# A change to a kernel

A Trainium2 kernel in raw Bass. Each change is traced through the code before it is run; then its result is given, and at the end why.

## The inputs

From the reference program:

~~~python
kernel_name = 'mk_metaformer_d1_conv_nhwc256_r4_55d271'
~~~

The reference program's inputs, by name, type and shape:

~~~text
x: float32 [1, 16, 128, 64]
L0_conv_ln_g: float32 [64]
L0_conv_ln_b: float32 [64]
L0_conv_Wq: float32 [64, 128]
L0_conv_Wkv: float32 [64, 256]
L0_conv_Wg: float32 [64, 128]
L0_conv_bg: float32 [128]
L0_conv_Wo: float32 [128, 64]
L0_conv_bo: float32 [64]
L0_ffn_Wr: float32 [64, 8]
L0_ffn_br: float32 [8]
L0_ffn_W1: float32 [8, 64, 128]
L0_ffn_b1: float32 [8, 128]
L0_ffn_W2: float32 [8, 128, 64]
L0_ffn_b2: float32 [8, 64]
L0_ffn_gamma: float32 [64]
L0_ffn_beta: float32 [64]
~~~

## The kernel

This version passes the check below. Parts that the changes do not touch are left out, as marked.

~~~python
from contextlib import ExitStack
import concourse.bass as bass
from concourse import mybir
F32 = mybir.dt.float32
F16 = mybir.dt.float16
U32 = mybir.dt.uint32
ALU = mybir.AluOpType
ACT = mybir.ActivationFunctionType
AX = mybir.AxisListType.X
ROWS, TOK, DIM = 16, 128, 64
HEADS, HD = 8, 16
INNER = HEADS * HD
EXPERTS, HID = 8, 128
TOKENS = ROWS * TOK
CHUNK = 4
CHUNKS = ROWS // CHUNK
EPS_OUTER, EPS_LN = 1e-6, 1e-5
CAPACITY = float(-(-TOKENS * 5 // (4 * EXPERTS)))
WSCALE = 64.0
SLOT, STACK = HD, 4 * HD
SHIFT = 3 * HD
QK = HEADS * STACK
K_AT = QK + SLOT
VCOLS = 32
GATED_AT = 4
FILL_1, FILL_2 = 7, 3
def metaformer_kernel(nc, x, ln_g, ln_b, Wq, Wkv, Wg, bg, Wo, bo, Wr, br, W1, b1, W2, b2, gamma, beta, out):
    x_d = x.rearrange("a s p d -> p (a s) d")
    out_d = out.rearrange("a s p d -> p (a s) d")
    ctx = ExitStack()
    with ctx:
        def sb(name, shape, dt=F32):
            return ctx.enter_context(nc.sbuf_tensor(name, shape, dt))
        def sem(name):
            return ctx.enter_context(nc.semaphore(name))
        x_all = sb("x_all", [TOK, ROWS, DIM])
        w_in = sb("w_in", [2 * DIM, 4 * INNER])
        w1_in = sb("w1_in", [2 * DIM, EXPERTS, HID])
        w2_in = sb("w2_in", [HID, EXPERTS, DIM])
        wo = sb("wo", [INNER, DIM])
        wr = sb("wr", [DIM, EXPERTS])
        br_row = sb("br_row", [1, EXPERTS])
        b1_t = sb("b1_t", [HID, EXPERTS])
        b2_b = sb("b2_b", [TOK, EXPERTS, DIM])
# ... lines 45 to 72 left out
        th = sb("th", [TOK, 4, INNER])
        prob = sb("prob", [TOK, 2, 2, 4, TOK])
        u_sb = sb("u_sb", [128, 2, 2, TOK])
        rden = sb("rden", [TOK, 4, HEADS])
# ... lines 77 to 108 left out
        mv3 = sb("mv3", [TOK, ROWS, 2])
        rstd3 = sb("rstd3", [TOK, ROWS])
        zc = sb("zc", [TOK, ROWS, DIM])
        zn = sb("zn", [TOK, ROWS, DIM])
        zg = sb("zg", [TOK, ROWS, DIM])
        res = sb("res", [TOK, ROWS, DIM])
        bank = [ctx.enter_context(nc.psum_tensor(f"bank{i}", [128, 512], F32)) for i in range(8)]
# ... lines 116 to 120 left out
        s1_p = [bank[B_S1 + a][:, :].rearrange("q (p k) -> q p k", p=4) for a in range(2)]
        s2_p = [bank[B_S2 + a][:, :].rearrange("k (p q) -> k p q", p=4) for a in range(2)]
        u_p = bank[B_U][:, 0:2 * TOK].rearrange("c (a q) -> c a q", a=2)
        ut_p = bank[B_UT][:, 0:2 * TOK].rearrange("q (h c) -> q h c", h=HEADS)
        y_p = bank[B_U][:, 2 * TOK:2 * TOK + DIM]
        x_tp_p = bank[B_U][:, 0:256].bitcast(F16).rearrange("c (s t) -> c s t", s=CHUNK)
        tn_tp_p = [bank[B_S1 + c][:, 0:256].bitcast(F16).rearrange("c (s t) -> c s t", s=CHUNK)
                   for c in range(CHUNKS)]
        mean_p = bank[B_TQK][0:DIM, 0:1]
        logits_p = bank[B_PROJ][0:1, 0:EXPERTS]
        shares_p = bank[7][:, 0:2]
        z_p = [bank[c][:, 0:CHUNK * DIM].rearrange("t (s d) -> t s d", s=CHUNK) for c in range(CHUNKS)]
        ld = {n: sem(f"loaded_{n}") for n in ("x0", "x1", "x2", "x3", "w", "lng", "lnb", "bo", "bg", "wo",
                                              "w1", "w2", "b1", "b2", "wr", "br", "gamma", "beta")}
# ... lines 135 to 141 left out
        mv_ok, rstd_ok, scaled_ok, xn_ok = sem("mv_ok"), sem("rstd_ok"), sem("scaled_ok"), sem("xn_ok")
        x_hi_ok, x_split_ok, x_tp, x_t_ok = sem("x_hi_ok"), sem("x_split_ok"), sem("x_tp"), sem("x_t_ok")
        x_bo_ok = sem("x_bo_ok")
        stats2_ok, mv2_ok, rstd2_ok, tn_ok = sem("stats2_ok"), sem("mv2_ok"), sem("rstd2_ok"), sem("tn_ok")
# ... lines 146 to 148 left out
        split_ok, gate_ok, tanh_done = sem("split_ok"), sem("gate_ok"), sem("tanh_done")
        tqk_done, tqk_copied = sem("tqk_done"), sem("tqk_copied")
        s1_done = [sem("s1_even_done"), sem("s1_odd_done")]
        max_done = [sem("max_even_done"), sem("max_odd_done")]
        tq2_done, tq2_copied = sem("tq2_done"), sem("tq2_copied")
        s2_done = [sem("s2_even_done"), sem("s2_odd_done")]
        exp_done = [sem("exp_even_done"), sem("exp_odd_done")]
        pv_done, u_copied, ut_done, ut_read = sem("pv_done"), sem("u_copied"), sem("ut_done"), sem("ut_read")
        og_ok, ogt_done, ogt_copied = sem("og_ok"), sem("ogt_done"), sem("ogt_copied")
        wo_done, t_ok = sem("wo_done"), sem("t_ok")
        mean_done, mean_ok, logits_done = sem("mean_done"), sem("mean_ok"), sem("logits_done")
        r_max, r_exp, top_i_ok = sem("r_max"), sem("r_exp"), sem("top_i_ok")
        shares_ok, shares_done, shares_b_ok = sem("shares_ok"), sem("shares_done"), sem("shares_b_ok")
        w1_sel_ok, b1_sel_ok, w2_sel_ok = sem("w1_sel_ok"), sem("b1_sel_ok"), sem("w2_sel_ok")
        fc1_done, gelu_done, fc2_done = sem("fc1_done"), sem("gelu_done"), sem("fc2_done")
        tn_b2_ok, t_beta_ok = sem("tn_b2_ok"), sem("t_beta_ok")
        z_ok, mv3_ok, rstd3_ok, zg_ok, zn_ok = sem("z_ok"), sem("mv3_ok"), sem("rstd3_ok"), sem("zg_ok"), sem("zn_ok")
        stats3_ok, zc_ok = sem("stats3_ok"), sem("zc_ok")
        res_ok = [sem(f"res{c}_ok") for c in range(CHUNKS)]
        stored = sem("stored")
        block = ctx.enter_context(nc.Block())
        WIDE = [TOK, CHUNK, DIM]
        def pipeline(order, at):
            for t in range(ROWS + max(d for d, _ in order)):
                if t in at:
                    at[t]()
                for distance, stage in order:
                    if 0 <= t - distance < ROWS:
                        stage(t - distance)
        def stack_slots(b, q_slot, k_slot):
            first = q_slot * SLOT
            apart = K_AT + (k_slot - q_slot) * SLOT
            v = stack[:, b, first:first + 2 * apart].rearrange("t (a c) -> t a c", a=2)
            return v[:, :, 0:QK].rearrange("t a (h c) -> t a h c", c=STACK)[:, :, :, 0:SLOT]
        def pair(b, which, p):
            first = which * K_AT + 2 * STACK * p
            return stack[:, b, first:first + 2 * STACK]
        @block.sync
        def _(sp):
            def twice(w):
                return w.unsqueeze(0).broadcast_to([2] + list(w.shape))
            def load_x(c):
                r = slice(c * CHUNK, (c + 1) * CHUNK)
                sp.dma_start(x_all[:, r, :], x_d[:, r, :]).then_inc(ld[f"x{c}"], 16)
            load_x(0)
            for dst, src in ((w_in[:, 0:INNER], Wq), (w_in[:, INNER:2 * INNER], Wkv[:, 0:INNER]),
                             (w_in[:, 2 * INNER:3 * INNER], Wg), (w_in[:, 3 * INNER:4 * INNER], Wkv[:, INNER:2 * INNER])):
                sp.dma_start(dst, twice(src)).then_inc(ld["w"], 16)
            load_x(1)
            load_x(2)
            load_x(3)
            sp.dma_start(wo[:, :], Wo).then_inc(ld["wo"], 16)
            for half in range(2):
                rows = slice(half * DIM, (half + 1) * DIM)
                sp.dma_start(w1_in[rows, :, :], W1.rearrange("e d f -> d e f")).then_inc(ld["w1"], 16)
            sp.dma_start(wr[:, :], Wr).then_inc(ld["wr"], 16)
            sp.dma_start(br_row[0:1, :], br.rearrange("(a e) -> a e", a=1)).then_inc(ld["br"], 16)
            sp.dma_start(w2_in[:, :, :], W2.rearrange("e f d -> f e d")).then_inc(ld["w2"], 16)
            sp.dma_start(b1_t[:, :], b1).then_inc(ld["b1"], 16)
            sp.dma_start(b2_b[:, :, :], b2.unsqueeze(0).broadcast_to([TOK, EXPERTS, DIM])).then_inc(ld["b2"], 16)
            for c in range(CHUNKS - 1):
                r = slice(c * CHUNK, (c + 1) * CHUNK)
                sp.wait_ge(res_ok[c], 1)
                sp.dma_start(out_d[:, r, :], res[:, r, :]).then_inc(stored, 16)
            sp.wait_ge(stored, 16 * CHUNKS)
        @block.scalar
        def _(act):
            act.wait_ge(consts, 2)
            nc.scalar.activation(table_warm[:, :], neg_half[:, 0:1], ACT.Exp)
            def bcast(v):
                return v.rearrange("(a d) -> a d", a=1).broadcast_to([TOK, v.shape[0]])
            for name, dst, src in (("lng", lng_b, ln_g), ("lnb", lnb_b, ln_b), ("bg", bg_b, bg), ("bo", bo_b, bo),
                                   ("gamma", gamma_b, gamma), ("beta", beta_b, beta)):
                act.dma_start(dst[:, :], bcast(src)).then_inc(ld[name], 16)
            def high_x(c):
                r = slice(c * CHUNK, (c + 1) * CHUNK)
                act.wait_ge(xn_ok, c + 1)
                nc.scalar.activation(x_split[:, r, 0, :], xn[:, r, :], ACT.Copy).then_inc(x_hi_ok, 1)
            def copy_x_t(c):
                act.wait_ge(x_tp, c + 1)
                nc.scalar.activation(x_t[:, c * CHUNK:(c + 1) * CHUNK, :], x_tp_p, ACT.Copy).then_inc(x_t_ok, 1)
            def projections(s):
                b = s % 4
                act.wait_ge(proj_done, s + 1)
                if s >= 4:
                    act.wait_ge(split_ok, s - 3)
                    act.wait_ge(gate_ok, s - 3)
                    act.wait_ge(tq2_done, s - 3)
                qk = proj_p[:, 0:2 * INNER].rearrange("t (a h c) -> t a h c", a=2, h=HEADS)
                nc.scalar.activation(stack_slots(b, 0, 0), qk, ACT.Copy, scale=1 / WSCALE)
                nc.scalar.activation(qkg[:, b, :], proj_p[:, 0:3 * INNER], ACT.Copy,
                                     scale=1 / WSCALE).then_inc(qkg_ok, 1)
                nc.scalar.activation(stack_slots(b, 1, 2), qk, ACT.Copy, scale=1 / WSCALE)
                if s >= 4:
                    act.wait_ge(pv_done, s - 3)
                nc.scalar.activation(v_aug[:, b, :, 0:HD],
                                     proj_p[:, 3 * INNER:4 * INNER].rearrange("t (h c) -> t h c", h=HEADS),
                                     ACT.Copy, scale=1 / WSCALE).then_inc(proj_copied, 1)
            def gates(s):
                b = s % 4
                act.wait_ge(gate_ok, s + 1)
                if s >= 4:
                    act.wait_ge(ut_read, s - 3)
                nc.scalar.activation(th[:, b, :], gate[:, b, :], ACT.Tanh, scale=0.5).then_inc(tanh_done, 1)
            def probabilities(s):
                b = s % 2
                for a in range(2):
                    act.wait_ge(s2_done[a], s + 1)
                    if s >= 2:
                        act.wait_ge(pv_done, s - 1)
                    nc.scalar.activation(prob[:, b, a], s2_p[a], ACT.Exp, scale=HD ** -0.5).then_inc(exp_done[a], 1)
            def outputs(s):
                b = s % 2
                act.wait_ge(pv_done, s + 1)
                if s >= 2:
                    act.wait_ge(ut_done, s - 1)
                nc.scalar.activation(u_sb[:, b], u_p, ACT.Copy).then_inc(u_copied, 1)
            def gated(s):
                b = s % 2
                act.wait_ge(ogt_done, s + 1)
                if s >= 2:
                    act.wait_ge(wo_done, s - 1)
                nc.scalar.activation(og_t[:, b, :], ogt_p, ACT.Copy).then_inc(ogt_copied, 1)
            def high_w1():
                act.wait_ge(ld["w1"], 32)
                for e in range(0, EXPERTS, 4):
                    nc.scalar.activation(w1_split[:, 0, e:e + 4], w1_in[:, e:e + 4, :], ACT.Copy,
                                         scale=WSCALE).then_inc(w1_hi_ok, 1)
            def high_t(c):
                r = slice(c * CHUNK, (c + 1) * CHUNK)
                act.wait_ge(tn_ok, c + 1)
                nc.scalar.activation(tn_split[:, r, 0, :], tn[:, r, :], ACT.Copy).then_inc(tn_hi_ok, 1)
            def copy_tn_t(c):
                act.wait_ge(tn_tp, c + 1)
                nc.scalar.activation(tn_t[:, c * CHUNK:(c + 1) * CHUNK, :], tn_tp_p[c], ACT.Copy).then_inc(tn_t_ok, 1)
            act.wait_ge(ld["w"], 4 * 16)
            nc.scalar.activation(w_hi[:, :], w_in[:, :], ACT.Copy, scale=WSCALE).then_inc(w_hi_ok, 1)
            high_x(0)
            copy_x_t(0)
            pipeline([(0, projections), (3, outputs), (4, gated), (2, probabilities), (1, gates)],
                     {1: lambda: high_x(1), 2: lambda: (copy_x_t(1), high_x(2)), 3: lambda: (copy_x_t(2), high_x(3)),
                      4: lambda: copy_x_t(3), 6: high_w1, 13: lambda: high_t(0), 17: lambda: high_t(1),
                      })
            copy_tn_t(0)
            copy_tn_t(1)
            high_t(2)
            def exponentials(n, src, width):
                act.wait_ge(r_max, n + 1)
                nc.scalar.activation(soft[0:1, n, 0:width], src, ACT.Exp, bias=soft_max[0:1, n:n + 1],
                                     accum_out=soft_sum[0:1, n:n + 1]).then_inc(r_exp, 1)
            high_t(3)
            exponentials(0, logits_p, EXPERTS)
            copy_tn_t(2)
            exponentials(1, capped[0:1, :], EXPERTS)
            copy_tn_t(3)
            exponentials(2, top_v[0:1, 0:2], 2)
            nc.scalar.activation(table_warm[:, :], neg_half[:, 0:1], ACT.Gelu)
            act.wait_ge(b1_sel_ok, 2)
            for c in range(CHUNKS):
                for j in range(2):
                    n = 2 * c + j
                    act.wait_ge(fc1_done, n + 1)
                    nc.scalar.activation(hid[:, j, c * 512:(c + 1) * 512], bank[n][:, :], ACT.Gelu,
                                         bias=b1_sel[:, j:j + 1], scale=1 / WSCALE).then_inc(gelu_done, 1)
            r = slice((CHUNKS - 1) * CHUNK, ROWS)
            act.wait_ge(res_ok[CHUNKS - 1], 1)
            act.dma_start(out_d[:, r, :], res[:, r, :]).then_inc(stored, 16)
        @block.vector
        def _(dve):
            order = [0]
            def then_next(instruction):
                order[0] += 1
                instruction.then_inc(dve_order, 1)
                dve.wait_ge(dve_order, order[0])
            nc.vector.memset(ones[:, :], 1.0).then_inc(consts, 1)
            nc.vector.memset(neg_half[:, :], -0.5).then_inc(consts, 1)
            def moments(c, src, stats, mv_, mv_sem):
                rows = range(c * CHUNK, (c + 1) * CHUNK)
                for s in rows:
                    last = nc.vector.bn_stats(stats[:, s, :], src[:, s, :])
                then_next(last)
                for s in rows:
                    last = nc.vector.bn_aggr(mv_[:, s, :], stats[:, s, :])
                last.then_inc(mv_sem, 1)
            def centered(c, src, mv_, mv_sem, dst):
                r = slice(c * CHUNK, (c + 1) * CHUNK)
                dve.wait_ge(mv_sem, c + 1)
                then_next(nc.vector.tensor_tensor(dst[:, r, :], src[:, r, :], mv_[:, r, 0:1].broadcast_to(WIDE), ALU.subtract))
            def scaled(c, rstd_, rstd_sem, dst):
                r = slice(c * CHUNK, (c + 1) * CHUNK)
                dve.wait_ge(rstd_sem, c + 1)
                return nc.vector.tensor_tensor(dst[:, r, :], dst[:, r, :], rstd_[:, r].unsqueeze(2).broadcast_to(WIDE), ALU.mult)
            def norm_x(c):
                centered(c, x_all, mv, mv_ok, xn)
                scaled(c, rstd, rstd_ok, xn).then_inc(scaled_ok, 1)
            def low_x(c):
                r = slice(c * CHUNK, (c + 1) * CHUNK)
                dve.wait_ge(x_hi_ok, c + 1)
                nc.vector.tensor_tensor(x_split[:, r, 1, :], xn[:, r, :], x_split[:, r, 0, :], ALU.subtract).then_inc(x_split_ok, 1)
            def copy_stacks(s):
                b = s % 2
                dve.wait_ge(tqk_done, s + 1)
                if s >= 2:
                    for a in range(2):
                        dve.wait_ge(s2_done[a], s - 1)
                nc.vector.tensor_copy(qk_t[:, b], tqk_p).then_inc(tqk_copied, 1)
            def maxima(s):
                b = s % 4
                for a in range(2):
                    dve.wait_ge(s1_done[a], s + 1)
                    q = stack[:, b, 0:QK].rearrange("t (p a c) -> t p a c", p=4, a=2)
                    nc.vector.tensor_reduce(q[:, :, a, SHIFT], s1_p[a], AX, ALU.max, negate=True).then_inc(max_done[a], 1)
            def copy_q(s):
                b = s % 2
                dve.wait_ge(tq2_done, s + 1)
                if s >= 2:
                    for a in range(2):
                        dve.wait_ge(s2_done[a], s - 1)
                nc.vector.tensor_copy(q2_t[:, b], tq2_p).then_inc(tq2_copied, 1)
            def gate_outputs(s):
                b = s % 4
                dve.wait_ge(ut_done, s + 1)
                dve.wait_ge(tanh_done, s + 1)
                if s >= 4:
                    dve.wait_ge(og_ok, s - 3)
                nc.vector.reciprocal(rden[:, b, :], ut_p[:, :, HD])
                nc.vector.scalar_tensor_tensor(out=og1[:, b, :].rearrange("t (h c) -> t h c", h=HEADS),
                                               in0=th[:, b, :].rearrange("t (h c) -> t h c", h=HEADS), scalar=1.0,
                                               in1=ut_p[:, :, 0:HD], op0=ALU.add, op1=ALU.mult).then_inc(ut_read, 1)
            def residual(s):
                dve.wait_ge(wo_done, s + 1)
                dve.wait_ge(x_bo_ok, s // CHUNK + 1)
                nc.vector.tensor_tensor(t_all[:, s, :], y_p, x_bo[:, s, :], ALU.add).then_inc(t_ok, 1)
            def row_stats(s):
                dve.wait_ge(t_ok, s + 1)
                nc.vector.bn_stats(stats2[:, s, :], t_all[:, s, :]).then_inc(stats2_ok, 1)
            def row_moments(s):
                dve.wait_ge(stats2_ok, s + 1)
                nc.vector.bn_aggr(mv2[:, s, :], stats2[:, s, :]).then_inc(mv2_ok, 1)
            def norm_t(c):
                r = slice(c * CHUNK, (c + 1) * CHUNK)
                dve.wait_ge(mv2_ok, (c + 1) * CHUNK)
                nc.vector.tensor_tensor(tc[:, r, :], t_all[:, r, :], mv2[:, r, 0:1].broadcast_to(WIDE),
                                        ALU.subtract).then_inc(tc_ok, 1)
                dve.wait_ge(tc_ok, c + 1)
                dve.wait_ge(rstd2_ok, c + 1)
                nc.vector.tensor_tensor(tn[:, r, :], tc[:, r, :], rstd2[:, r].unsqueeze(2).broadcast_to(WIDE),
                                        ALU.mult).then_inc(tn_ok, 1)
            def low_w1():
                for e in range(0, EXPERTS, 4):
                    dve.wait_ge(w1_hi_ok, e // 4 + 1)
                    nc.vector.scalar_tensor_tensor(out=w1_split[:, 1, e:e + 4], in0=w1_in[:, e:e + 4, :], scalar=WSCALE,
                                                   in1=w1_split[:, 0, e:e + 4], op0=ALU.mult,
                                                   op1=ALU.subtract).then_inc(w1_split_ok, 1)
# ... lines 403 to 405 left out
            then_next(scaled(0, rstd, rstd_ok, xn))
            first = xn[:, 0:CHUNK, :]
            dve.wait_ge(ld["lng"], 16)
            then_next(nc.vector.tensor_tensor(first, first, lng_b[:, :].unsqueeze(1).broadcast_to(WIDE), ALU.mult))
            dve.wait_ge(ld["lnb"], 16)
            nc.vector.tensor_tensor(first, first, lnb_b[:, :].unsqueeze(1).broadcast_to(WIDE), ALU.add).then_inc(xn_ok, 1)
            low_x(0)
            dve.wait_ge(w_hi_ok, 1)
            nc.vector.scalar_tensor_tensor(out=w_lo[:, :], in0=w_in[:, :], scalar=WSCALE, in1=w_hi[:, :],
                                           op0=ALU.mult, op1=ALU.subtract).then_inc(w_lo_ok, 1)
            for c in range(1, CHUNKS):
                dve.wait_ge(ld[f"x{c}"], 16)
                moments(c, x_all, stats, mv, mv_ok)
            norm_x(1)
            dve.wait_ge(buffers_ok, 1)
            pipeline([(1, maxima), (3, gate_outputs), (5, residual), (6, row_stats), (7, row_moments),
                      (0, copy_stacks), (1, copy_q)],
                     {1: lambda: (low_x(1), norm_x(2)), 2: lambda: (low_x(2), norm_x(3)), 3: lambda: low_x(3),
                      7: low_w1, 12: lambda: norm_t(0), 16: lambda: norm_t(1)})
            norm_t(2)
            norm_t(3)
            dve.wait_ge(mean_done, 1)
            nc.vector.tensor_scalar(mean_col[:, :], mean_p, 1.0 / TOKENS, None, ALU.mult).then_inc(mean_ok, 1)
            dve.wait_ge(logits_done, 1)
            nc.vector.tensor_reduce(soft_max[0:1, 0:1], logits_p, AX, ALU.max, negate=True).then_inc(r_max, 1)
            dve.wait_ge(r_exp, 1)
            then_next(nc.vector.reciprocal(soft_inv[0:1, 0:1], soft_sum[0:1, 0:1]))
            then_next(nc.vector.tensor_scalar(capped[0:1, :], soft[0:1, 0, :], soft_inv[0:1, 0:1], CAPACITY / TOKENS,
                                              ALU.mult, ALU.min))
            nc.vector.tensor_reduce(soft_max[0:1, 1:2], capped[0:1, :], AX, ALU.max, negate=True).then_inc(r_max, 1)
            dve.wait_ge(r_exp, 2)
            then_next(nc.vector.reciprocal(soft_inv[0:1, 1:2], soft_sum[0:1, 1:2]))
            then_next(nc.vector.tensor_scalar(weights[0:1, :], soft[0:1, 1, :], soft_inv[0:1, 1:2], None, ALU.mult))
            then_next(nc.vector.max(top_v[0:1, :], weights[0:1, :]))
            nc.vector.tensor_scalar(soft_max[0:1, 2:3], top_v[0:1, 0:1], -1.0, None, ALU.mult).then_inc(r_max, 1)
            nc.vector.max_index(top_i[0:1, :], top_v[0:1, :], weights[0:1, :]).then_inc(top_i_ok, 1)
# ... lines 442 to 457 left out
            def add_z(c):
                r = slice(c * CHUNK, (c + 1) * CHUNK)
                dve.wait_ge(fc2_done, c + 1)
                dve.wait_ge(tn_b2_ok, c + 1)
                nc.vector.tensor_tensor(z[:, r, :], z_p[c], tn_b2[:, r, :], ALU.add).then_inc(z_ok, 1)
            def stats_z(c):
                dve.wait_ge(z_ok, c + 1)
                for s in range(c * CHUNK, (c + 1) * CHUNK):
                    last = nc.vector.bn_stats(stats3[:, s, :], z[:, s, :])
                last.then_inc(stats3_ok, 1)
            def moments_z(c):
                dve.wait_ge(stats3_ok, c + 1)
                for s in range(c * CHUNK, (c + 1) * CHUNK):
                    last = nc.vector.bn_aggr(mv3[:, s, :], stats3[:, s, :])
                last.then_inc(mv3_ok, 1)
            def center_z(c):
                r = slice(c * CHUNK, (c + 1) * CHUNK)
                dve.wait_ge(mv3_ok, c + 1)
                nc.vector.tensor_tensor(zc[:, r, :], z[:, r, :], mv3[:, r, 0:1].broadcast_to(WIDE), ALU.subtract).then_inc(zc_ok, 1)
            def weight_z(c):
                r = slice(c * CHUNK, (c + 1) * CHUNK)
                dve.wait_ge(zc_ok, c + 1)
                dve.wait_ge(ld["gamma"], 16)
                nc.vector.tensor_tensor(zg[:, r, :], zc[:, r, :], gamma_b[:, :].unsqueeze(1).broadcast_to(WIDE),
                                        ALU.mult).then_inc(zg_ok, 1)
            def scale_z(c):
                r = slice(c * CHUNK, (c + 1) * CHUNK)
                dve.wait_ge(rstd3_ok, c + 1)
                dve.wait_ge(zg_ok, c + 1)
                nc.vector.tensor_tensor(zn[:, r, :], zg[:, r, :], rstd3[:, r].unsqueeze(2).broadcast_to(WIDE),
                                        ALU.mult).then_inc(zn_ok, 1)
            for c in range(CHUNKS):
                add_z(c)
                if c > 0:
                    weight_z(c - 1)
                stats_z(c)
                if c > 0:
                    scale_z(c - 1)
                moments_z(c)
                center_z(c)
            c = CHUNKS - 2
            r = slice(c * CHUNK, (c + 1) * CHUNK)
            dve.wait_ge(t_beta_ok, CHUNKS)
            dve.wait_ge(zn_ok, c + 1)
            nc.vector.tensor_tensor(res[:, r, :], zn[:, r, :], t_beta[:, r, :], ALU.add).then_inc(res_ok[c], 1)
            c = CHUNKS - 1
            weight_z(c)
            dve.wait_ge(rstd3_ok, c + 1)
            dve.wait_ge(zg_ok, c + 1)
            for s in range(c * CHUNK, ROWS):
                last = nc.vector.scalar_tensor_tensor(out=res[:, s, :], in0=zg[:, s, :], scalar=rstd3[:, s:s + 1],
                                                      in1=t_beta[:, s, :], op0=ALU.mult, op1=ALU.add)
            last.then_inc(res_ok[c], 1)
        @block.gpsimd
        def _(pool):
            order = [0]
            def then_next(instruction):
                order[0] += 1
                instruction.then_inc(pool_order, 1)
                pool.wait_ge(pool_order, order[0])
            def power(c, mv_, rstd_, scale, eps, rstd_sem):
                r = slice(c * CHUNK, (c + 1) * CHUNK)
                then_next(nc.gpsimd.tensor_scalar(rstd_[:, r], mv_[:, r, 1], scale, eps, ALU.mult, ALU.add))
                nc.gpsimd.tensor_tensor(rstd_[:, r], rstd_[:, r], neg_half[:, r], ALU.pow).then_inc(rstd_sem, 1)
            def power_x(c):
                pool.wait_ge(mv_ok, c + 1)
                power(c, mv, rstd, 1.0 + EPS_LN, EPS_LN * EPS_OUTER, rstd_ok)
            def weight_x(c):
                r = slice(c * CHUNK, (c + 1) * CHUNK)
                pool.wait_ge(scaled_ok, c)
                pool.wait_ge(ld["lng"], 16)
                then_next(nc.gpsimd.tensor_tensor(xn[:, r, :], xn[:, r, :], lng_b[:, :].unsqueeze(1).broadcast_to(WIDE), ALU.mult))
                pool.wait_ge(ld["lnb"], 16)
                nc.gpsimd.tensor_tensor(xn[:, r, :], xn[:, r, :], lnb_b[:, :].unsqueeze(1).broadcast_to(WIDE),
                                        ALU.add).then_inc(xn_ok, 1)
            def add_bo(c):
                r = slice(c * CHUNK, (c + 1) * CHUNK)
                pool.wait_ge(ld[f"x{c}"], 16)
                pool.wait_ge(ld["bo"], 16)
                nc.gpsimd.tensor_tensor(x_bo[:, r, :], x_all[:, r, :], bo_b[:, :].unsqueeze(1).broadcast_to(WIDE),
                                        ALU.add).then_inc(x_bo_ok, 1)
            def power_t(c):
                pool.wait_ge(mv2_ok, (c + 1) * CHUNK)
                power(c, mv2, rstd2, 1.0, EPS_LN, rstd2_ok)
            def low_t(c):
                r = slice(c * CHUNK, (c + 1) * CHUNK)
                pool.wait_ge(tn_ok, c + 1)
                pool.wait_ge(tn_hi_ok, c + 1)
                nc.gpsimd.tensor_tensor(tn_split[:, r, 1, :], tn[:, r, :], tn_split[:, r, 0, :], ALU.subtract).then_inc(tn_split_ok, 1)
            def add_beta(c):
                r = slice(c * CHUNK, (c + 1) * CHUNK)
                pool.wait_ge(ld["beta"], 16)
                pool.wait_ge(t_ok, (c + 1) * CHUNK)
                nc.gpsimd.tensor_tensor(t_beta[:, r, :], t_all[:, r, :], beta_b[:, :].unsqueeze(1).broadcast_to(WIDE),
                                        ALU.add).then_inc(t_beta_ok, 1)
            def gate_input(s):
                b = s % 4
                pool.wait_ge(qkg_ok, s + 1)
                if s >= 4:
                    pool.wait_ge(tanh_done, s - 3)
                nc.gpsimd.tensor_tensor(gate[:, b, :], qkg[:, b, 2 * INNER:3 * INNER], bg_b[:, :], ALU.add).then_inc(gate_ok, 1)
            def low(s):
                b = s % 4
                pool.wait_ge(qkg_ok, s + 1)
                nc.gpsimd.tensor_tensor(stack_slots(b, 2, 1),
                                        qkg[:, b, 0:2 * INNER].rearrange("t (a h c) -> t a h c", a=2, h=HEADS),
                                        stack_slots(b, 0, 0), ALU.subtract).then_inc(split_ok, 1)
            def divide(s):
                b = s % 4
                pool.wait_ge(ut_read, s + 1)
                if s >= 4:
                    pool.wait_ge(ogt_done, s - 3)
                nc.gpsimd.tensor_tensor(og[:, b, :].rearrange("t (h c) -> t h c", h=HEADS),
                                        og1[:, b, :].rearrange("t (h c) -> t h c", h=HEADS),
                                        rden[:, b, :].unsqueeze(2).broadcast_to([TOK, HEADS, HD]),
                                        ALU.mult).then_inc(og_ok, 1)
            pool.wait_ge(consts, 2)
            nc.gpsimd.affine_select(out=ident[:, :], in_=ones[:, :], compare_op=ALU.is_equal, fill=0.0, base=0,
                                    pattern=[[-1, 128]], channel_multiplier=1).then_inc(ident_ok, 1)
            pool.wait_ge(ident_ok, 1)
            nc.gpsimd.tensor_copy(ident16[:, :], ident[:, :]).then_inc(ident_ok, 1)
            power_x(0)
            for first in (0, K_AT):
                v = stack[:, :, first:first + QK].rearrange("t b (h c) -> t b h c", c=STACK)
                nc.gpsimd.memset(v[:, :, :, SHIFT:STACK], 0.0)
            then_next(nc.gpsimd.memset(v_aug[:, :, :, HD:VCOLS], 0.0))
            nc.gpsimd.memset(v[:, :, :, SHIFT], 1.0)
            then_next(nc.gpsimd.memset(v_aug[:, :, :, HD], 2.0))
            pool.sem_inc(buffers_ok, 1)
            for c in range(1, CHUNKS):
                power_x(c)
            pool.wait_ge(ld["bg"], 16)
            pipeline([(0, low), (0, gate_input), (3, divide)],
                     {1: lambda: weight_x(1), 2: lambda: weight_x(2), 3: lambda: weight_x(3),
                      4: lambda: add_bo(0), 5: lambda: add_bo(1), 6: lambda: add_bo(2), 7: lambda: add_bo(3),
                      11: lambda: power_t(0), 13: lambda: low_t(0), 15: lambda: power_t(1), 17: lambda: low_t(1)})
            power_t(2)
            power_t(3)
            low_t(2)
            low_t(3)
            for c in range(CHUNKS):
                add_beta(c)
            pool.wait_ge(top_i_ok, 1)
            expert = [pool.value_load(top_i[0:1, j:j + 1], min_val=0, max_val=EXPERTS - 1) for j in range(2)]
            pool.wait_ge(ld["b1"], 16)
            for j in range(2):
                nc.gpsimd.tensor_copy(b1_sel[:, j:j + 1], b1_t[:, bass.ds(expert[j], 1)]).then_inc(b1_sel_ok, 1)
            pool.wait_ge(ld["b2"], 16)
            for j in range(2):
                last = nc.gpsimd.tensor_copy(b2_pick[:, j, :], b2_b[:, bass.ds(expert[j], 1), :].rearrange("t e d -> t (e d)"))
            then_next(last)
            pool.wait_ge(shares_b_ok, 1)
            for j in range(2):
                last = nc.gpsimd.tensor_scalar(b2_part[:, j, :], b2_pick[:, j, :], shares_b[:, j:j + 1], None, ALU.mult)
            then_next(last)
            then_next(nc.gpsimd.tensor_tensor(b2_sel[:, :], b2_part[:, 0, :], b2_part[:, 1, :], ALU.add))
            for c in range(CHUNKS):
                r = slice(c * CHUNK, (c + 1) * CHUNK)
                nc.gpsimd.tensor_tensor(tn_b2[:, r, :], tn[:, r, :], b2_sel[:, :].unsqueeze(1).broadcast_to(WIDE),
                                        ALU.add).then_inc(tn_b2_ok, 1)
            for c in range(CHUNKS):
                pool.wait_ge(mv3_ok, c + 1)
                power(c, mv3, rstd3, 1.0, EPS_LN, rstd3_ok)
                if 0 < c < CHUNKS - 1:
                    r = slice((c - 1) * CHUNK, c * CHUNK)
                    pool.wait_ge(zn_ok, c)
                    nc.gpsimd.tensor_tensor(res[:, r, :], zn[:, r, :], t_beta[:, r, :], ALU.add).then_inc(res_ok[c - 1], 1)
        @block.tensor
        def _(pe):
            def transpose_x(c):
                pe.wait_ge(x_split_ok, c + 1)
                if c > 0:
                    pe.wait_ge(x_t_ok, c)
                if c == 3:
                    pe.wait_ge(u_copied, 1)
                for i in range(CHUNK):
                    last = nc.tensor.transpose(x_tp_p[:, i, :], x_split[:, c * CHUNK + i].rearrange("t l d -> t (l d)"),
                                               ident16[:, :])
                last.then_inc(x_tp, 1)
            def project(s):
                pe.wait_ge(x_t_ok, s // CHUNK + 1)
                if s > 0:
                    pe.wait_ge(proj_copied, s)
                if s > GATED_AT:
                    pe.wait_ge(ogt_copied, s - GATED_AT)
                nc.tensor.matmul(proj_p, x_t[:, s, :], w_hi[:, :], start=True, stop=False)
                nc.tensor.matmul(proj_p, x_t[:, s, :], w_lo[:, :], start=False, stop=True).then_inc(proj_done, 1)
            def transpose_stacks(s):
                b = s % 4
                pe.wait_ge(split_ok, s + 1)
                pe.wait_ge(proj_copied, s + 1)
                if s > 0:
                    pe.wait_ge(tqk_copied, s)
                for which in range(2):
                    for p in range(4):
                        last = nc.tensor.transpose(tqk_p[:, which, p, :], pair(b, which, p), ident16[:, :])
                last.then_inc(tqk_done, 1)
            def scores(a):
                def stage(s):
                    b, r = s % 2, slice(64 * a, 64 * a + SHIFT)
                    pe.wait_ge(tqk_copied, s + 1)
                    if s > 0:
                        pe.wait_ge(max_done[a], s)
                    for p in range(4):
                        last = nc.tensor.matmul(s1_p[a][:, p, :], qk_t[r, b, 0, p, :], qk_t[r, b, 1, p, :],
                                                start=True, stop=True)
                    last.then_inc(s1_done[a], 1)
                return stage
            def transpose_q(s):
                b = s % 4
                for a in range(2):
                    pe.wait_ge(max_done[a], s + 1)
                if s > 0:
                    pe.wait_ge(tq2_copied, s)
                if s > 1:
                    pe.wait_ge(ut_read, s - 1)
                for p in range(4):
                    last = nc.tensor.transpose(tq2_p[:, p, :], pair(b, 0, p), ident16[:, :])
                last.then_inc(tq2_done, 1)
            def shifted_scores(a):
                def stage(s):
                    b, r = s % 2, slice(64 * a, 64 * a + STACK)
                    pe.wait_ge(tq2_copied, s + 1)
                    if s > 0:
                        pe.wait_ge(exp_done[a], s)
                    for p in range(4):
                        last = nc.tensor.matmul(s2_p[a][:, p, :], qk_t[r, b, 1, p, :], q2_t[r, b, p, :],
                                                start=True, stop=True)
                    last.then_inc(s2_done[a], 1)
                return stage
            def values(s):
                b = s % 4
                for a in range(2):
                    pe.wait_ge(exp_done[a], s + 1)
                pe.wait_ge(proj_copied, s + 1)
                pe.wait_ge(x_t_ok, CHUNKS if s > 0 else CHUNKS - 1)
                if s > 0:
                    pe.wait_ge(u_copied, s)
                if s > 2:
                    pe.wait_ge(t_ok, s - 2)
                for a in range(2):
                    for p in range(4):
                        last = nc.tensor.matmul(u_p[32 * p:32 * p + 32, a, :], v_aug[:, b, 2 * p + a, :],
                                                prob[:, s % 2, a, p, :], start=True, stop=True)
                last.then_inc(pv_done, 1)
            def transpose_outputs(s):
                pe.wait_ge(u_copied, s + 1)
                pe.wait_ge(tq2_copied, min(s + 2, ROWS))
                if s == ROWS - 1:
                    pe.wait_ge(ut_read, s)
                for a in range(2):
                    last = nc.tensor.transpose(ut_p.rearrange("q (p a) c -> q p a c", a=2)[:, :, a, :],
                                               u_sb[:, s % 2, a, :], ident[:, :])
                last.then_inc(ut_done, 1)
            def transpose_gated(s):
                pe.wait_ge(og_ok, s + 1)
                pe.wait_ge(proj_copied, min(s + GATED_AT + 1, ROWS))
                if s > 0:
                    pe.wait_ge(ogt_copied, s)
                nc.tensor.transpose(ogt_p, og[:, s % 4, :], ident[:, :]).then_inc(ogt_done, 1)
            def project_out(s):
                if s == 0:
                    pe.wait_ge(ld["wo"], 16)
                pe.wait_ge(ogt_copied, s + 1)
                pe.wait_ge(u_copied, min(s + 3, ROWS))
                if s > 0:
                    pe.wait_ge(t_ok, s)
                nc.tensor.matmul(y_p, og_t[:, s % 2, :], wo[:, :], start=True, stop=True).then_inc(wo_done, 1)
            def sum_tokens(c):
                pe.wait_ge(tc_ok, c + 1)
                pe.wait_ge(rstd2_ok, c + 1)
                if c == 0:
                    pe.wait_ge(tqk_copied, ROWS)
                for s in range(c * CHUNK, (c + 1) * CHUNK):
                    last = nc.tensor.matmul(mean_p, tc[:, s, :], rstd2[:, s:s + 1], start=s == 0, stop=s == ROWS - 1)
                if c == CHUNKS - 1:
                    last.then_inc(mean_done, 1)
            def transpose_tn(c):
                pe.wait_ge(tn_split_ok, c + 1)
                if c < 2:
                    pe.wait_ge(max_done[c], ROWS)
                else:
                    pe.wait_ge(exp_done[c - 2], ROWS)
                for i in range(CHUNK):
                    last = nc.tensor.transpose(tn_tp_p[c][:, i, :],
                                               tn_split[:, c * CHUNK + i].rearrange("t l d -> t (l d)"), ident16[:, :])
                last.then_inc(tn_tp, 1)
            def stay_warm(target, columns, count):
                with pe.Fori(0, count):
                    for _ in range(4):
                        nc.tensor.matmul(target, ident16[:, :], columns, start=True, stop=True)
            pe.wait_ge(ident_ok, 2)
            stay_warm(bank[B_S1][:, 0:256], ones[:, :].bitcast(F16), FILL_1)
            transpose_x(0)
            pe.wait_ge(w_hi_ok, 1)
            pe.wait_ge(w_lo_ok, 1)
            def stacks_ready():
                pe.wait_ge(buffers_ok, 1)
            pipeline([(0, project), (1, transpose_stacks), (2, transpose_q), (3, values), (1, scores(0)),
                      (GATED_AT, transpose_gated), (1, scores(1)), (2, shifted_scores(0)), (2, shifted_scores(1)),
                      (3, transpose_outputs), (5, project_out)],
                     {1: stacks_ready, 2: lambda: transpose_x(1), 3: lambda: transpose_x(2), 4: lambda: transpose_x(3),
                      19: lambda: (transpose_tn(0), transpose_tn(1))})
            pe.wait_ge(ld["wr"], 16)
            pe.wait_ge(ld["br"], 16)
            nc.tensor.matmul(logits_p, ones[0:1, 0:1], br_row[0:1, :], start=True, stop=False)
            for c in range(CHUNKS):
                sum_tokens(c)
            pe.wait_ge(mean_ok, 1)
            nc.tensor.matmul(logits_p, mean_col[:, :], wr[:, :], start=False, stop=True).then_inc(logits_done, 1)
            transpose_tn(2)
            transpose_tn(3)
            pe.wait_ge(t_ok, ROWS)
            stay_warm(bank[B_U][:, 0:256], ones[:, :].bitcast(F16), FILL_2)
            def fc1(c):
                pe.wait_ge(tn_t_ok, c + 1)
                for j in range(2):
                    n = 2 * c + j
                    if c == 0:
                        pe.wait_ge(w1_sel_ok, j + 1)
# ... lines 778 to 786 left out
            def fc2(c):
                pe.wait_ge(gelu_done, 2 * c + 2)
                pe.wait_ge(w2_sel_ok, 2)
                for i in range(CHUNK):
                    s = c * CHUNK + i
                    for j in range(2):
                        last = nc.tensor.matmul(z_p[c][:, i, :], hid[:, j, s * TOK:(s + 1) * TOK], w2_sel[:, j, :],
                                                start=j == 0, stop=j == 1)
                last.then_inc(fc2_done, 1)
# ... lines 796 to 798 left out
            fc1(1)
            for c in range(CHUNKS):
                fc2(c)
                if c + 2 < CHUNKS:
                    fc1(c + 2)
_ORDER = ["x", "L0_conv_ln_g", "L0_conv_ln_b", "L0_conv_Wq", "L0_conv_Wkv", "L0_conv_Wg", "L0_conv_bg", "L0_conv_Wo",
          "L0_conv_bo", "L0_ffn_Wr", "L0_ffn_br", "L0_ffn_W1", "L0_ffn_b1", "L0_ffn_W2", "L0_ffn_b2", "L0_ffn_gamma",
          "L0_ffn_beta"]
_COLUMNS = ("L0_ffn_b1",)
def kernel(**inputs):
# ... lines 809 to 814 left out
    for name in _ORDER:
# ... lines 816 to 820 left out
        args.append(nc.dram_tensor(f"in_{name}", a.shape, _mybir.dt.from_np(a.dtype), kind="ExternalInput").ap())
    args.append(nc.dram_tensor("out_0", (1, ROWS, TOK, DIM), _mybir.dt.float32, kind="ExternalOutput").ap())
    metaformer_kernel(nc, *args)
    return _run(nc, [arrays], core_ids=[0]).results[0]["out_0"]
~~~

## The check

Each version is built for the chip and then run in the instruction-level simulator with its race detector on. The run must end, and the outputs must be finite and agree with the reference within bounds. A version can fail by a data race, a semaphore race, a deadlock, NaN or inf, wrong values, a read of memory that it has not written, or a refusal by the build. The simulator fills memory that was never written with NaN and refuses most reads of bytes that still belong to an earlier tile.

## Change 1, to the kernel above

~~~diff
--- before.py
+++ after.py
@@ -24,6 +24,8 @@
 VCOLS = 32
 GATED_AT = 4
 FILL_1, FILL_2 = 7, 3
+X_AT = (0, 3, 4, 5)
+W1_AT = 8
 def metaformer_kernel(nc, x, ln_g, ln_b, Wq, Wkv, Wg, bg, Wo, bo, Wr, br, W1, b1, W2, b2, gamma, beta, out):
     x_d = x.rearrange("a s p d -> p (a s) d")
     out_d = out.rearrange("a s p d -> p (a s) d")
@@ -163,6 +165,7 @@
         fc1_done, gelu_done, fc2_done = sem("fc1_done"), sem("gelu_done"), sem("fc2_done")
         tn_b2_ok, t_beta_ok = sem("tn_b2_ok"), sem("t_beta_ok")
         z_ok, mv3_ok, rstd3_ok, zg_ok, zn_ok = sem("z_ok"), sem("mv3_ok"), sem("rstd3_ok"), sem("zg_ok"), sem("zn_ok")
+        zn_act_ok = sem("zn_act_ok")
         stats3_ok, zc_ok = sem("stats3_ok"), sem("zc_ok")
         res_ok = [sem(f"res{c}_ok") for c in range(CHUNKS)]
         stored = sem("stored")
@@ -286,9 +289,10 @@
             high_x(0)
             copy_x_t(0)
             pipeline([(0, projections), (3, outputs), (4, gated), (2, probabilities), (1, gates)],
-                     {1: lambda: high_x(1), 2: lambda: (copy_x_t(1), high_x(2)), 3: lambda: (copy_x_t(2), high_x(3)),
-                      4: lambda: copy_x_t(3), 6: high_w1, 13: lambda: high_t(0), 17: lambda: high_t(1),
-                      })
+                     {X_AT[1] - 1: lambda: high_x(1), X_AT[1]: lambda: copy_x_t(1),
+                      X_AT[2] - 1: lambda: high_x(2), X_AT[2]: lambda: copy_x_t(2),
+                      X_AT[3] - 1: lambda: high_x(3), X_AT[3]: lambda: copy_x_t(3),
+                      W1_AT: high_w1, 13: lambda: high_t(0), 17: lambda: high_t(1)})
             copy_tn_t(0)
             copy_tn_t(1)
             high_t(2)
@@ -310,6 +314,12 @@
                     act.wait_ge(fc1_done, n + 1)
                     nc.scalar.activation(hid[:, j, c * 512:(c + 1) * 512], bank[n][:, :], ACT.Gelu,
                                          bias=b1_sel[:, j:j + 1], scale=1 / WSCALE).then_inc(gelu_done, 1)
+            for c in range(1, CHUNKS - 1):
+                act.wait_ge(zg_ok, c + 1)
+                act.wait_ge(rstd3_ok, c + 1)
+                for s in range(c * CHUNK, (c + 1) * CHUNK):
+                    last = nc.scalar.activation(zn[:, s, :], zg[:, s, :], ACT.Copy, scale=rstd3[:, s:s + 1])
+                last.then_inc(zn_act_ok, 1)
             r = slice((CHUNKS - 1) * CHUNK, ROWS)
             act.wait_ge(res_ok[CHUNKS - 1], 1)
             act.dma_start(out_d[:, r, :], res[:, r, :]).then_inc(stored, 16)
@@ -420,8 +430,10 @@
             dve.wait_ge(buffers_ok, 1)
             pipeline([(1, maxima), (3, gate_outputs), (5, residual), (6, row_stats), (7, row_moments),
                       (0, copy_stacks), (1, copy_q)],
-                     {1: lambda: (low_x(1), norm_x(2)), 2: lambda: (low_x(2), norm_x(3)), 3: lambda: low_x(3),
-                      7: low_w1, 12: lambda: norm_t(0), 16: lambda: norm_t(1)})
+                     {X_AT[1] - 1: lambda: low_x(1),
+                      X_AT[2] - 2: lambda: norm_x(2), X_AT[2] - 1: lambda: low_x(2),
+                      X_AT[3] - 2: lambda: norm_x(3), X_AT[3] - 1: lambda: low_x(3),
+                      W1_AT + 1: low_w1, 12: lambda: norm_t(0), 16: lambda: norm_t(1)})
             norm_t(2)
             norm_t(3)
             dve.wait_ge(mean_done, 1)
@@ -491,17 +503,17 @@
                 if c > 0:
                     weight_z(c - 1)
                 stats_z(c)
-                if c > 0:
-                    scale_z(c - 1)
+                if c == 1:
+                    scale_z(0)
                 moments_z(c)
                 center_z(c)
+            weight_z(CHUNKS - 1)
             c = CHUNKS - 2
             r = slice(c * CHUNK, (c + 1) * CHUNK)
             dve.wait_ge(t_beta_ok, CHUNKS)
-            dve.wait_ge(zn_ok, c + 1)
+            dve.wait_ge(zn_act_ok, 2)
             nc.vector.tensor_tensor(res[:, r, :], zn[:, r, :], t_beta[:, r, :], ALU.add).then_inc(res_ok[c], 1)
             c = CHUNKS - 1
-            weight_z(c)
             dve.wait_ge(rstd3_ok, c + 1)
             dve.wait_ge(zg_ok, c + 1)
             for s in range(c * CHUNK, ROWS):
@@ -584,11 +596,12 @@
             nc.gpsimd.memset(v[:, :, :, SHIFT], 1.0)
             then_next(nc.gpsimd.memset(v_aug[:, :, :, HD], 2.0))
             pool.sem_inc(buffers_ok, 1)
-            for c in range(1, CHUNKS):
-                power_x(c)
+            power_x(1)
             pool.wait_ge(ld["bg"], 16)
             pipeline([(0, low), (0, gate_input), (3, divide)],
-                     {1: lambda: weight_x(1), 2: lambda: weight_x(2), 3: lambda: weight_x(3),
+                     {X_AT[1] - 1: lambda: weight_x(1),
+                      X_AT[2] - 3: lambda: power_x(2), X_AT[2] - 1: lambda: weight_x(2),
+                      X_AT[3] - 3: lambda: power_x(3), X_AT[3] - 1: lambda: weight_x(3),
                       4: lambda: add_bo(0), 5: lambda: add_bo(1), 6: lambda: add_bo(2), 7: lambda: add_bo(3),
                       11: lambda: power_t(0), 13: lambda: low_t(0), 15: lambda: power_t(1), 17: lambda: low_t(1)})
             power_t(2)
@@ -620,7 +633,10 @@
                 power(c, mv3, rstd3, 1.0, EPS_LN, rstd3_ok)
                 if 0 < c < CHUNKS - 1:
                     r = slice((c - 1) * CHUNK, c * CHUNK)
-                    pool.wait_ge(zn_ok, c)
+                    if c == 1:
+                        pool.wait_ge(zn_ok, 1)
+                    else:
+                        pool.wait_ge(zn_act_ok, 1)
                     nc.gpsimd.tensor_tensor(res[:, r, :], zn[:, r, :], t_beta[:, r, :], ALU.add).then_inc(res_ok[c - 1], 1)
         @block.tensor
         def _(pe):
@@ -628,8 +644,10 @@
                 pe.wait_ge(x_split_ok, c + 1)
                 if c > 0:
                     pe.wait_ge(x_t_ok, c)
-                if c == 3:
-                    pe.wait_ge(u_copied, 1)
+                if X_AT[c] > 3:
+                    pe.wait_ge(u_copied, X_AT[c] - 3)
+                if X_AT[c] > 5:
+                    pe.wait_ge(t_ok, X_AT[c] - 5)
                 for i in range(CHUNK):
                     last = nc.tensor.transpose(x_tp_p[:, i, :], x_split[:, c * CHUNK + i].rearrange("t l d -> t (l d)"),
                                                ident16[:, :])
@@ -690,7 +708,7 @@
                 for a in range(2):
                     pe.wait_ge(exp_done[a], s + 1)
                 pe.wait_ge(proj_copied, s + 1)
-                pe.wait_ge(x_t_ok, CHUNKS if s > 0 else CHUNKS - 1)
+                pe.wait_ge(x_t_ok, sum(at <= s + 3 for at in X_AT))
                 if s > 0:
                     pe.wait_ge(u_copied, s)
                 if s > 2:
@@ -756,8 +774,8 @@
             pipeline([(0, project), (1, transpose_stacks), (2, transpose_q), (3, values), (1, scores(0)),
                       (GATED_AT, transpose_gated), (1, scores(1)), (2, shifted_scores(0)), (2, shifted_scores(1)),
                       (3, transpose_outputs), (5, project_out)],
-                     {1: stacks_ready, 2: lambda: transpose_x(1), 3: lambda: transpose_x(2), 4: lambda: transpose_x(3),
-                      19: lambda: (transpose_tn(0), transpose_tn(1))})
+                     {1: stacks_ready, X_AT[1]: lambda: transpose_x(1), X_AT[2]: lambda: transpose_x(2),
+                      X_AT[3]: lambda: transpose_x(3), 19: lambda: (transpose_tn(0), transpose_tn(1))})
             pe.wait_ge(ld["wr"], 16)
             pe.wait_ge(ld["br"], 16)
             nc.tensor.matmul(logits_p, ones[0:1, 0:1], br_row[0:1, :], start=True, stop=False)
~~~

### Trace

1. Hunks in order.
   - Constants `X_AT = (0, 3, 4, 5)` and `W1_AT = 8`.
   - New semaphore `zn_act_ok`.
   - ACT `pipeline` dictionary: keys for `high_x`, `copy_x_t` and `high_w1` become expressions.
   - ACT tail: Copy activations write `zn` rows 4 to 11 from `zg`, with scale `rstd3[:, s:s + 1]`.
   - DVE `pipeline` dictionary: keys for `low_x`, `norm_x` and `low_w1`.
   - DVE tail: `scale_z` only for chunk 0, `weight_z(3)` moved up, wait on `zn_act_ok` 2.
   - Pool: `power_x(2)` and `power_x(3)` move into its dictionary, and `weight_x` gets new keys.
   - Pool tail: waits `zn_ok` 1 or `zn_act_ok` 1.
   - PE: `transpose_x` waits on `u_copied` and `t_ok` by `X_AT`, `values` waits on a count of `x_t_ok`, and the PE dictionary gets new keys.

2. PE dictionary. Its keys evaluate to 1, `X_AT[1]` = 3, `X_AT[2]` = 4, `X_AT[3]` = 5 and 19. All are distinct, so `transpose_x(1)`, `transpose_x(2)` and `transpose_x(3)` run at t = 3, 4 and 5, before that trip's stages. Row 4 is first projected at t = 4, so the placement itself is in time.

3. ACT dictionary. The keys in written order are 2 (`high_x(1)`), 3 (`copy_x_t(1)`), 3 (`high_x(2)`), 4 (`copy_x_t(2)`), 4 (`high_x(3)`), 5 (`copy_x_t(3)`), 8, 13 and 17. Can one key hold two actions? A Python dictionary literal keeps the last value for a repeated key, and `pipeline` does a single `at[t]()`. The old text used tuples inside one lambda, `2: lambda: (copy_x_t(1), high_x(2))`; the new text has separate entries. So key 3 keeps only `high_x(2)` and key 4 keeps only `high_x(3)`. `copy_x_t(1)` and `copy_x_t(2)` are never emitted. `x_t_ok` gets increments only from `copy_x_t(0)` and `copy_x_t(3)`, at most 2.

4. DVE dictionary. The keys are 2 (`low_x(1)`), 2 (`norm_x(2)`), 3 (`low_x(2)`), 3 (`norm_x(3)`), 4 (`low_x(3)`), 9, 12 and 16. `X_AT[2] - 2` is 2 and `X_AT[3] - 2` is 3. Hence `low_x(1)` and `low_x(2)` are lost. `x_split_ok` counts only `low_x(0)` and `low_x(3)`.

5. Pool dictionary. The keys are 2 (`weight_x(1)`), 1 (`power_x(2)`), 3 (`weight_x(2)`), 2 (`power_x(3)`), 4 (`weight_x(3)`), 4 (`add_bo(0)`), 5, 6, 7 and later ones. Key 2 keeps `power_x(3)`, and key 4 keeps `add_bo(0)`. `weight_x(1)` and `weight_x(3)` vanish. `xn_ok` can be raised only by the DVE for chunk 0 and by `weight_x(2)`, at t = 3.

6. First trips, to find what stops. Before the loop, the DVE raises `xn_ok` to 1, `low_x(0)` raises `x_split_ok` to 1, PE transposes chunk 0 and ACT copies it, so `x_t_ok` is 1. `power_x(1)` precedes the Pool loop, so `norm_x(1)` gets its `rstd_ok` 2. Nothing stops there.
   - t = 0: PE `project(0)`, ACT `projections(0)`, Pool `low(0)` and `gate_input(0)`.
   - t = 1: Pool `power_x(2)` waits `mv_ok` 3, which the DVE raises in its loop of `moments` before `norm_x(1)`. ACT `projections(1)` raises `qkg_ok` to 2, and Pool `low(1)` proceeds.

7. ACT at t = 2 starts with `high_x(1)`: `act.wait_ge(xn_ok, c + 1)` is `xn_ok >= 2`. Who supplies the 2? Only `weight_x(2)`, which Pool issues at t = 3. Before it, Pool at t = 2 runs `power_x(3)` and then `low(2)`, whose wait is `pool.wait_ge(qkg_ok, s + 1)`, that is `qkg_ok >= 3`. The third increment of `qkg_ok` comes from ACT `projections(2)`, which follows `high_x(1)` at t = 2 in the same stream. ACT waits for Pool and Pool waits for ACT. The cycle is closed and does not depend on timing.

8. Could another engine break it? `xn_ok` has no further increment in the printed lines: DVE once, and `weight_x`. `qkg_ok` is incremented only by `projections`. Lines 403 to 405 are left out; they precede the first `xn` scaling on DVE and are unchanged by the diff. PE stops at t = 3: `transpose_x(1)` waits `x_split_ok >= 2`, whose next increment would be `low_x(3)`, which itself waits `x_hi_ok >= 4`, and `high_x(3)` stands behind the blocked ACT stream.

9. Could a race occur before the stop? The early moved accesses are `power_x(2)` and `power_x(3)` on Pool, and `norm_x(2)` on DVE. `power` uses `then_next` between its two Pool operations and increments `rstd_ok` last; `scaled` waits `rstd_ok >= c + 1`. `mv` for chunks 2 and 3 is awaited through `mv_ok` 3 and 4. The in-place `xn` product follows `then_next` in `centered`. These are ordered. PE's `transpose_x(1)`, which would share bank `B_U` with `u_p`, is never reached. For chunk 0 the new conditions `X_AT[c] > 3` and `X_AT[c] > 5` are false, as they should be at the start.

10. Tail, briefly. `zn_ok` would now reach only 1, matching Pool's wait of 1 for chunk 0. ACT waits `zg_ok` 2 and 3 and `rstd3_ok` 2 and 3, and `weight_z(2)` is issued in DVE trip c = 3 without needing ACT's `zn`. `zn_act_ok` goes to 1 and then 2, with Pool reading chunk 1 at 1 and DVE chunk 2 at 2. The ACT Copy takes a `[128, 1]` scale from SBUF, which the Trainium skill's ScalarE page describes as a per-partition pointer operand. Each row has its own bytes of `zn`. That part holds together, though it is never reached.

11. `values(s)` counts `sum(at <= s + 3 for at in X_AT)`: 2 for s = 0, 3 for s = 1, 4 from s = 2. With `x_t_ok` capped at 2 by step 3, `values(1)` could never pass, a second independent stop.

12. Weighing: repeated dictionary keys silently drop seven actions (two on ACT, two on DVE, two on Pool by keys 2 and 4, and none on PE). The list just given sums to six, so six is the correct count. The earliest consequence is the ACT and Pool cycle at t = 2, certain on every schedule and met before any value reaches the output. The forecast is a deadlock.

Verdict before the run: it deadlocks (chance of passing: 2 in 100).

### Result

The version deadlocked.

~~~text
DeadlockException: Deadlock detected!
simulate(): machine quiescent with 19 timeline(s) still parked — deadlock:
  core 0 I-104: parked on SemWait { wait: SyncWait { sync_type: semaphore, id: 130, ant_name: Some("xn_ok"), wait_mode: sem_ge_imm, wait_value: Some(2), wait_reg: None }, receive_overhead_ns: 8 }
  core 0 I-1184: parked on SemWait { wait: SyncWait { sync_type: semaphore, id: 146, ant_name: Some("qkg_ok"), wait_mode: sem_ge_imm, wait_value: Some(3), wait_reg: None }, receive_overhead_ns: 35 }
[cut]
~~~

## Trying a fix

Steps 3 to 7 found it: six actions are lost to repeated keys. I-104, `xn_ok` 2, is ACT's `high_x(1)`; I-1184, `qkg_ok` 3, is Pool's `low(2)`. The rest is cut. Merging colliding entries restores every action on ACT, DVE and Pool.

~~~diff
--- before.py
+++ after.py
@@ -290,7 +290,6 @@
             copy_x_t(0)
             pipeline([(0, projections), (3, outputs), (4, gated), (2, probabilities), (1, gates)],
-                     {X_AT[1] - 1: lambda: high_x(1), X_AT[1]: lambda: copy_x_t(1),
-                      X_AT[2] - 1: lambda: high_x(2), X_AT[2]: lambda: copy_x_t(2),
-                      X_AT[3] - 1: lambda: high_x(3), X_AT[3]: lambda: copy_x_t(3),
+                     {X_AT[1] - 1: lambda: high_x(1), X_AT[1]: lambda: (copy_x_t(1), high_x(2)),
+                      X_AT[2]: lambda: (copy_x_t(2), high_x(3)), X_AT[3]: lambda: copy_x_t(3),
                       W1_AT: high_w1, 13: lambda: high_t(0), 17: lambda: high_t(1)})
             copy_tn_t(0)
@@ -431,7 +430,6 @@
             pipeline([(1, maxima), (3, gate_outputs), (5, residual), (6, row_stats), (7, row_moments),
                       (0, copy_stacks), (1, copy_q)],
-                     {X_AT[1] - 1: lambda: low_x(1),
-                      X_AT[2] - 2: lambda: norm_x(2), X_AT[2] - 1: lambda: low_x(2),
-                      X_AT[3] - 2: lambda: norm_x(3), X_AT[3] - 1: lambda: low_x(3),
+                     {X_AT[1] - 1: lambda: (low_x(1), norm_x(2)),
+                      X_AT[2] - 1: lambda: (low_x(2), norm_x(3)), X_AT[3] - 1: lambda: low_x(3),
                       W1_AT + 1: low_w1, 12: lambda: norm_t(0), 16: lambda: norm_t(1)})
             norm_t(2)
@@ -600,8 +598,7 @@
             pool.wait_ge(ld["bg"], 16)
             pipeline([(0, low), (0, gate_input), (3, divide)],
-                     {X_AT[1] - 1: lambda: weight_x(1),
-                      X_AT[2] - 3: lambda: power_x(2), X_AT[2] - 1: lambda: weight_x(2),
-                      X_AT[3] - 3: lambda: power_x(3), X_AT[3] - 1: lambda: weight_x(3),
-                      4: lambda: add_bo(0), 5: lambda: add_bo(1), 6: lambda: add_bo(2), 7: lambda: add_bo(3),
+                     {X_AT[2] - 3: lambda: power_x(2), X_AT[1] - 1: lambda: (weight_x(1), power_x(3)),
+                      X_AT[2] - 1: lambda: weight_x(2), X_AT[3] - 1: lambda: (weight_x(3), add_bo(0)),
+                      5: lambda: add_bo(1), 6: lambda: add_bo(2), 7: lambda: add_bo(3),
                       11: lambda: power_t(0), 13: lambda: low_t(0), 15: lambda: power_t(1), 17: lambda: low_t(1)})
             power_t(2)
~~~

Pool now issues `weight_x(1)` before `low(2)`, so `high_x(1)` passes and `projections(2)` feeds `qkg_ok`. Chunks 1 to 3 reach PE at trips 3, 4 and 5, and `x_t_ok` reaches 4 for `values(2)`. `transpose_x(2)` and `transpose_x(3)` wait for `u_copied` 1 and 2, in reach. The remaining risk is the tail that never ran, where ACT scales `zn`; its counts close, so a pass is likely. Chance of passing: 90 in 100.

The patched version passed the check.

The pass bears out the repeated keys as the fault, and the tail in which ACT scales `zn` now ran clean too; the patched version was not run on a chip. The patch cures the fault by restoring all six actions. It gives up part of the free placement: for instance, `high_x(2)` now goes by `X_AT[1]`, and `power_x(3)` by `X_AT[1] - 1`. `at[t]()` in `pipeline` still takes one entry per trip, so other `X_AT` values could collide again.

## Why change 1 failed

The rule comes from the code: `pipeline` looks up one entry per trip with `at[t]()`, and a Python dictionary display keeps only the last value of a repeated key. Before the change the keys were distinct literals, and actions that shared a trip sat in one tuple lambda. A chip would be harmed too: the increments are absent from the program, and the Trainium skill's page on debugging hangs lists unsatisfiable semaphore waits as a cause.

The trace in hindsight. The forecast was right. Step 7 decided it, resting on the lost keys of step 5. Step 12 first says "seven actions"; the count is six, as it then corrects itself. Step 9 says `transpose_x(1)` "is never reached"; PE does reach its wait for `x_split_ok` 2 at t = 3, as step 8 has it, and only the transposes are not issued. The further stops in steps 8 and 11 follow from the same lost keys and are absent in the patched version. Step 8 takes it that the left-out lines 403 to 405 do not raise `xn_ok`; the message's wait for `xn_ok` 2 bears that out.

To carry over. When the keys of a schedule dictionary change, evaluate every key per engine and look for repeats. A repeat drops an action with its writes and its semaphore increments, and a wait that needs one of those increments may never end.
